# A change to a kernel

A Trainium2 kernel in raw Bass. Each change is traced through the code before it is run; then its result is given, and at the end why.

## The inputs

From the reference program:

~~~python
kernel_name = 'mk_xattn_ffn_d1_seqx_r8_34cb50'
~~~

The reference program's inputs, by name, type and shape:

~~~text
x: float32 [4, 256, 256]
ctx_1024: float32 [4, 256, 128]
L0_xattn_in_proj_w: float32 [256, 128]
L0_xattn_conv_w: float32 [256, 4]
L0_xattn_conv_b: float32 [256]
L0_xattn_x_proj_w: float32 [40, 256]
L0_xattn_dt_proj_w: float32 [256, 8]
L0_xattn_dt_proj_b: float32 [256]
L0_xattn_A_log: float32 [256, 16]
L0_xattn_D: float32 [256]
L0_ffn_gate_w: float32 [1024, 256]
L0_ffn_gate_b: float32 [1024]
L0_ffn_val_w: float32 [1024, 256]
L0_ffn_val_b: float32 [1024]
L0_ffn_out_w: float32 [256, 1024]
L0_ffn_out_b: float32 [256]
~~~

## The kernel

This version passes the check below. Parts that the changes do not touch are left out, as marked.

~~~python
from contextlib import ExitStack
import concourse.bass as bass
from concourse import mybir
F32 = mybir.dt.float32
BF16 = mybir.dt.bfloat16
I32 = mybir.dt.int32
ALU = mybir.AluOpType
ACT = mybir.ActivationFunctionType
AX = mybir.AxisListType
P = 128
B, L, DM, DI = 4, 256, 128, 256
G, BG = 2, 2
EH, LB = DI // P, L // P
NS, DR, TAPS = 16, 8, 4
GT = BG * LB
W = BG * L
HID = 4 * DI
HT = HID // P
BANK = 512
CH = HID // BANK
MAGIC = 12582912.0
RSQRT_SEED = float(0x5F3759DF)
# ... lines 23 to 38 stand in the diff
        order += [f"gate{g}{t}{c}" for t in range(GT) for c in range(CH)]
        order += [f"val{g}{t}{c}" for t in range(GT) for c in range(CH)]
        for t in range(GT):
            order += [f"gt{g}{t}{k}" for k in range(CH)] + [f"out{g}{t}"]
    return {name: (i % 2, i // 2) for i, name in enumerate(order)}
def block_program(nc, x, ctx, in_proj_w, conv_w, conv_b, x_proj_w, dt_proj_w, dt_proj_b, A_log, D,
# ... lines 45 to 47 left out
    with stack:
        def sb(name, shape, dt=F32):
            return stack.enter_context(nc.sbuf_tensor(name, shape, dt))
        def pb(name, shape, dt=F32):
            return stack.enter_context(nc.psum_tensor(name, shape, dt))
        def sem(name):
# ... lines 54 to 60 stand in the diff
        convw = sb("convw", [P, EH, TAPS])
        convb = sb("convb", [P, EH])
        xproj = sb("xproj", [DR + 2 * NS, DI])
        dtw = sb("dtw", [P, EH, DR])
# ... lines 65 to 68 left out
        gw = wstage[:, 0].rearrange("p (t d) -> p t d", t=HT)
        vw = wstage[:, 1].rearrange("p (t d) -> p t d", t=HT)
        ow = wstage[:, 2].rearrange("p (t h) -> p t h", t=EH)
        gbias = sb("gbias", [SPLIT, HID])
        vbias = sb("vbias", [SPLIT, HID])
        obias = sb("obias", [P, DI])
        wtap = sb("wtap", [P, TAPS, EH, DM])
# ... lines 76 to 101 stand in the diff
        xhat = sb("xhat", [P, B * LB, DI])
        szT = sb("szT", [P, G, GT, DI])
        wabs = sb("wabs", [P, 4])
        wgam = sb("wgam", [P, 4])
        wrec = sb("wrec", [P, 4])
        junk = xhat[:].rearrange("p t d -> p (t d)")
# ... lines 108 to 110 left out
        grow = sb("grow", [SPLIT, HID], BF16)
        vrow = sb("vrow", [SPLIT, HID], BF16)
        bpart = wtapT[:].rearrange("p k h e -> p (k h e)").bitcast(BF16)[0:SPLIT].rearrange("p (m n) -> p m n", m=2)
# ... lines 114 to 119 left out
        acol = sb("acol", [SPLIT, W], BF16)
        qT = sb("qT", [P, 2, W], BF16)
        gv = wstage[:, 0:2].rearrange("p a b -> p (a b)").rearrange("p (t h) -> p t h", t=GT)
# ... lines 123 to 130 stand in the diff
        s_x = [sem(f"x_loaded{g}") for g in range(G)]
        s_w, s_bias = sem("weights_loaded"), sem("biases_loaded")
        s_out = sem("out_stored")
        s_pool, s_dve, s_act = sem("pool_chain"), sem("dve_chain"), sem("act_chain")
        s_ident, s_const = sem("ident_ready"), sem("constants_ready")
        full = [sem(f"work_full{i}") for i in range(2)]
        read = [sem(f"work_read{i}") for i in range(2)]
        s_wtap = sem("wtap_ready")
        s_xhat = sem("xhat_ready")
        s_cparts = sem("cparts_ready")
        s_expln = sem("exp_and_ln_ready")
# ... lines 142 to 148 stand in the diff
        s_wst = sem("wstate_ready")
        s_ysum = sem("ysum_steps")
        s_gated = sem("ysum_read")
        s_wabs, s_wrec, s_wmag, s_wclip = (sem(n) for n in ("wabs_ready", "wrec_ready", "wmag_ready", "wclip_ready"))
        s_bpool, s_bact = sem("bias_pool_steps"), sem("bias_act_steps")
        s_x1, s_x1b = sem("x1_ready"), sem("x1b_ready")
        s_apart, s_q, s_deq = sem("apart_ready"), sem("q_ready"), sem("dequant_ready")
        s_gq = sem("gq_ready")
        s_fin = sem("fin_ready")
        block = stack.enter_context(nc.Block())
        def wait_full(eng, name):
            bank, k = TILE[name]
            eng.wait_ge(full[bank], k + 1)
            return work[bank]
        def release(ins, name):
            ins.then_inc(read[TILE[name][0]], 1)
        def wait_read(eng, name):
            bank, k = TILE[name]
# ... lines 167 to 174 stand in the diff
                sp.dma_start(ctx_in[:, g * GT:(g + 1) * GT], ctx_v[:, g * GT:(g + 1) * GT]).then_inc(s_ctx[g], 16)
            for g in range(G):
                sp.dma_start(x_in[:, g * GT:(g + 1) * GT], x_v[:, g * GT:(g + 1) * GT]).then_inc(s_x[g], 16)
            sp.dma_start(gw, gate_w.rearrange("(t p) d -> p t d", p=P)).then_inc(s_w, 16)
            sp.dma_start(vw, val_w.rearrange("(t p) d -> p t d", p=P)).then_inc(s_w, 16)
            sp.dma_start(ow, out_w.rearrange("(t p) d -> p t d", p=P)).then_inc(s_w, 16)
            row = lambda v, n: v.rearrange("(a n) -> a n", a=1).to_broadcast([n, v.shape[0]])
            sp.dma_start(gbias[:], row(gate_b, SPLIT)).then_inc(s_bias, 16)
            sp.dma_start(vbias[:], row(val_b, SPLIT)).then_inc(s_bias, 16)
            sp.dma_start(obias[:], row(out_b, P)).then_inc(s_bias, 16)
            out_v = out.rearrange("b (c p) d -> p (b c) d", p=P)
            for k in range(G * GT):
                sp.wait_ge(s_fin, k + 1)
                sp.dma_start(out_v[:, k], fin[:, k % GT]).then_inc(s_out, 16)
            sp.wait_ge(s_out, 16 * G * GT)
        @block.gpsimd
        def _(pool):
            done = [0]
            def link(ins):
                done[0] += 1
                ins.then_inc(s_pool, 1)
                pool.wait_ge(s_pool, done[0])
# ... lines 197 to 233 stand in the diff
                    v = w.rearrange("p a b -> p (a b)")
                    nc.gpsimd.tensor_scalar(v, v, MAGIC + 1.0, MAGIC - 1.0, ALU.min, ALU.max).then_inc(s_wclip, 1)
            def scale_biases():
                pool.wait_ge(s_bias, 48)
                pool.wait_ge(s_wrec, 1)
                for m, v in enumerate((gbias, vbias)):
                    nc.gpsimd.tensor_scalar(v[:], v[:], wrec[0:SPLIT, m:m + 1], 1.0,
                                            ALU.mult, ALU.mult).then_inc(s_bpool, 1)
            def bias_rest(k):
                for m, v in enumerate((gbias, vbias)):
                    pool.wait_ge(s_bact, 2 * k + m + 1)
                    nc.gpsimd.tensor_tensor(v[:], v[:], bpart[:, m], ALU.subtract).then_inc(s_bpool, 1)
            def residual(g):
# ... lines 247 to 250 left out
                    last = nc.gpsimd.tensor_tensor(x1b[:, t], x1[:, t], obias[:], ALU.add)
# ... lines 252 to 258 stand in the diff
                        clip_weights()
# ... lines 260 to 267 left out
        def _(act):
            done = [0]
            def link(ins):
# ... lines 271 to 276 stand in the diff
                             (dtb, dt_proj_b.rearrange("(h p) -> p h", p=P)),
                             (alog, A_log.rearrange("(h p) k -> p h k", p=P)),
                             (dskip, D.rearrange("(h p) -> p h", p=P))):
# ... lines 280 to 297 stand in the diff
                    release(nc.scalar.activation(u[:, g, eh], t[:], ACT.Silu, bias=convb[:, eh:eh + 1]), f"xc{g}{eh}")
            def projections(g):
                t = wait_full(act, f"proj{g}")
# ... lines 301 to 309 stand in the diff
                    act.wait_ge(s_du, EH * (g - 1) + eh + 1)
                nc.scalar.activation(mag[:, eh], t[:], ACT.Abs, bias=dtb[:, eh:eh + 1])
                release(nc.scalar.activation(pre[:, eh], t[:], ACT.Identity, bias=dtb[:, eh:eh + 1]), f"pre{g}{eh}")
            def exp_ln(g, eh):
# ... lines 314 to 323 stand in the diff
                release(nc.scalar.activation(szT[:, g, b * LB:(b + 1) * LB].rearrange("p c e -> p (c e)"), t[:],
                                             ACT.Silu), f"z{k}")
            def decays(i):
                g, j = divmod(i, UNITS)
# ... lines 328 to 351 stand in the diff
                if m < 2:
                    dst = (gwT, vwT)[m][:, k // 2, (k % 2) * BANK:(k % 2 + 1) * BANK]
# ... lines 354 to 367 stand in the diff
                release(nc.scalar.activation(acol[:], t[0:SPLIT, :], ACT.Copy), name)
                for k in range(2):
                    t = wait_full(act, f"q{g}{k}")
                    release(nc.scalar.activation(qT[:, :, k * 2 * P:(k + 1) * 2 * P],
                                                 t[:].rearrange("p (d t) -> p d t", d=2), ACT.Copy, bias=-MAGIC),
                            f"q{g}{k}")
            def ffn_silu(g, t, c):
# ... lines 375 to 378 left out
                release(nc.scalar.activation(gv[:, t, c * BANK:(c + 1) * BANK], bank[:], ACT.Silu,
                                             scale=gam[:, 2, t:t + 1]), name)
            def ffn_hidden(g, step):
                t, k = divmod(step, 3)
                if k == CH:
                    return
                name = f"gt{g}{t}{k}"
                bank = wait_full(act, name)
                release(nc.scalar.activation(gT[:, t % 2, 4 * k:4 * k + 4].rearrange("p h t -> p (h t)"), bank[:],
                                             ACT.Copy, bias=-MAGIC), name)
            act.wait_ge(s_small, 16 * 6)
            channels(0)
# ... lines 391 to 439 stand in the diff
            for k in range(12):
                ffn_hidden(1, k)
        @block.vector
        def _(dve):
            done = [0]
            def link(ins):
                done[0] += 1
                ins.then_inc(s_dve, 1)
                dve.wait_ge(s_dve, done[0])
# ... lines 449 to 460 left out
            def normalise(dst, src, tiles):
# ... lines 462 to 466 left out
                link(last)
                rsqrt(nv[:, 1, 0:tiles], mv[:, 0:tiles, 1], tiles)
                for t in range(tiles):
# ... lines 470 to 484 stand in the diff
            def split_c(g):
                wait_read(dve, f"proj{g}")
                dve.wait_ge(s_const, 1)
                link(nc.vector.tensor_copy(split_hi[:], proj[:]))
                nc.vector.tensor_copy(cparts[32:64, g], split_hi[32:64])
                link(nc.vector.tensor_tensor(proj[64:CROW], proj[64:CROW], split_hi[64:CROW], ALU.subtract))
                link(nc.vector.tensor_copy(split_mid[64:CROW], proj[64:CROW]))
                nc.vector.tensor_copy(cparts[64:96, g], split_mid[64:96])
                link(nc.vector.tensor_tensor(proj[96:CROW], proj[96:CROW], split_mid[96:CROW], ALU.subtract))
# ... lines 494 to 502 stand in the diff
                link(nc.vector.tensor_tensor(delta[:, g, eh], t, lnw[:, eh], ALU.add))
# ... lines 504 to 520 stand in the diff
                if g:
                    dve.wait_ge(s_x1b, g)
                for b in range(BG):
                    wait_read(dve, f"z{BG * g + b}")
                v = x1.rearrange("p t e -> p (t e)")
                ins = nc.vector.tensor_tensor(v, ysum[:].rearrange("p t e -> p (t e)"),
# ... lines 527 to 532 left out
            def weight_scales():
                t = wait_full(dve, "wsum")
                release(nc.vector.tensor_scalar(wgam[:, 0:3], t[:, 0:3], 1.0 / (DI * HID), FLOOR, ALU.mult, ALU.max),
                        "wsum")
                wait_read(dve, "wsum")
                nc.vector.reciprocal(wrec[:, 0:3], wgam[:, 0:3]).then_inc(s_wrec, 1)
# ... lines 539 to 542 left out
            def ffn_input(g):
# ... lines 544 to 552 left out
                for t in range(GT):
                    nc.vector.tensor_scalar(hn[:, t], hn[:, t], gam[:, 1, t:t + 1], MAGIC,
                                            ALU.mult, ALU.add).then_inc(s_q, 1)
# ... lines 556 to 564 left out
            def ffn_value(g, t, c):
                name = f"val{g}{t}{c}"
                bank = wait_full(dve, name)
                wait_read(dve, f"gate{g}{t}{c}")
                v = gv[:, t, c * BANK:(c + 1) * BANK]
                release(nc.vector.scalar_tensor_tensor(v, bank[:], gam[:, 3, t:t + 1], v, ALU.mult, ALU.mult), name)
            def ffn_quantise(g, t):
                wait_read(dve, f"val{g}{t}{CH - 1}")
# ... lines 573 to 577 left out
                nc.vector.tensor_scalar(gv[:, t], gv[:, t], gam[:, 6, t:t + 1], MAGIC,
                                        ALU.mult, ALU.add).then_inc(s_gq, 1)
            def ffn_output(g, t):
                name = f"out{g}{t}"
                bank = wait_full(dve, name)
                dve.wait_ge(s_x1b, g + 1)
                if g:
                    dve.wait_ge(s_out, 16 * (GT * (g - 1) + GT))
                ins = nc.vector.scalar_tensor_tensor(fin[:, t], bank[:, 0:DI], gam[:, 7, t:t + 1], x1b[:, t],
                                                     ALU.mult, ALU.add)
# ... lines 588 to 605 stand in the diff
                scan(UNITS + j)
                if j:
                    weigh(UNITS + j - 1)
# ... lines 609 to 623 stand in the diff
                for c in range(CH):
# ... lines 625 to 629 left out
        def _(pe):
            def work_tile(name):
                bank, k = TILE[name]
                if k:
                    pe.wait_ge(read[bank], k)
                return work[bank]
            def fill(ins, name):
                ins.then_inc(full[TILE[name][0]], 1)
# ... lines 638 to 653 stand in the diff
                    t = work_tile(name)
                for eh in range(EH):
                    pe.wait_ge(s_wtap, EH * k + eh + 1)
                    o = ((k % 2) * EH + eh) * P
# ... lines 658 to 670 stand in the diff
                    wait_read(pe, "conv1")
                wait_read(pe, f"ctx{g}")
# ... lines 673 to 679 left out
            def project(g):
                name = f"proj{g}"
                t = work_tile(name)
                if g == 0:
                    wait_read(pe, "xproj")
                for eh in range(EH):
                    wait_read(pe, f"xc{g}{eh}")
# ... lines 687 to 699 stand in the diff
                wait_read(pe, f"proj{g}")
                if g == 0:
                    wait_read(pe, "dtw")
                fill(nc.tensor.matmul(t[:], lhsT=dtwT[:, eh], rhs=proj[0:DR], start=True, stop=True), name)
            def gates(k):
                name = f"z{k}"
                t = work_tile(name)
                pe.wait_ge(s_xhat, 1)
                for sb_ in range(LB):
                    for lb in range(LB):
# ... lines 710 to 722 stand in the diff
                                            rhs=ident[:], start=start and k % LB == 0, stop=True,
                                            is_transpose=True, skip_group_check=True)
                return last
            def skips(g):
                if g:
                    pe.wait_ge(s_gated, g)
# ... lines 729 to 756 stand in the diff
                fill(nc.tensor.matmul(t[:, 0:3], lhsT=ones[:], rhs=wabs[:, 0:3], start=True, stop=True), "wsum")
            def weight_rows(m, k):
                name = f"w{'gvo'[m]}{k}"
                t = work_tile(name)
                pe.wait_ge(s_wclip, m + 1)
                for b in range(4):
                    if m < 2:
                        src = (gw, vw)[m][:, (k % 2) * 4 + b, (k // 2) * P:(k // 2 + 1) * P]
                    else:
                        src = ow[:, b % 2, (2 * k + b // 2) * P:(2 * k + b // 2 + 1) * P]
                    last = turn(t[:, b * P:(b + 1) * P], src)
                fill(last, name)
# ... lines 769 to 784 left out
            def ffn_product(g, t, c, kind):
                name = f"{kind}{g}{t}{c}"
                bank = work_tile(name)
                if t == 0 and c == 0 and kind == "gate":
                    wait_read(pe, f"q{g}1")
                    wait_read(pe, "wv3")
                    pe.wait_ge(s_bact, 6)
                wT, rows = (gwT, grow) if kind == "gate" else (vwT, vrow)
# ... lines 793 to 798 left out
            def ffn_hidden(g, t, k):
                name = f"gt{g}{t}{k}"
                bank = work_tile(name)
                pe.wait_ge(s_gq, GT * g + t + 1)
                for h in range(4):
                    last = turn(bank[:, h * P:(h + 1) * P], gv[:, t, (4 * k + h) * P:(4 * k + h + 1) * P])
                fill(last, name)
            def ffn_output(g, t):
                name = f"out{g}{t}"
                bank = work_tile(name)
                wait_read(pe, f"gt{g}{t}{CH - 1}")
                for h in range(HT):
                    last = nc.tensor.matmul(bank[:, 0:DI], lhsT=gT[:, t % 2, h], rhs=owT[:, h], start=h == 0,
                                            stop=h == HT - 1)
                fill(last, name)
# ... lines 814 to 825 stand in the diff
                        ffn_output(g, t)
            convolve(0)
# ... lines 828 to 863 stand in the diff
_INS = ["x", "ctx_1024", "L0_xattn_in_proj_w", "L0_xattn_conv_w", "L0_xattn_conv_b", "L0_xattn_x_proj_w",
# ... lines 865 to 880 left out
~~~

## The check

Each version is built for the chip and then run in the instruction-level simulator with its race detector on. The run must end, and the outputs must be finite and agree with the reference within bounds. A version can fail by a data race, a semaphore race, a deadlock, NaN or inf, wrong values, a read of memory that it has not written, or a refusal by the build. The simulator fills memory that was never written with NaN and refuses most reads of bytes that still belong to an earlier tile. The race detector takes semaphore waits and drains, with what follows from them, as order. Queue order serves between TensorE's matmuls and transposes, except in the row-tile case below; on another engine it does not order a compute instruction's write after an earlier compute instruction's read, whatever the distance. It also counts as data races, when nothing orders them, two engines on one PSUM bank and 32-partition quadrant, reads included; two matmuls from different row tiles of one tiling mode into one bank and quadrant; and two Pool instructions in which different Q7 cores both read or both write the same 16 partitions, the cores being counted from each operand's start partition. A wait on an engine's compute instruction covers its earlier compute instructions. Most reads of SBUF or PSUM bytes last written under another tensor's name are refused, padding included.

## Change 1, to the kernel above

~~~diff
--- before.py
+++ after.py
@@ -23,16 +23,16 @@
 EPS = 1e-5
 FLOOR = 1e-5
 QMAX = 127.0
-ND = 11
+NDR = 3
 NST = 3
-NG = 4
+NWS = 4
 UNITS = NS * EH
-CROW = 112
+CROW = P
+BIAS_AT = (20, 21, 25, 26, 30, 31)
 SPLIT = 96
 def work_tiles():
-    order = ["xproj", "dtw", "conv0", "conv1", "ctx0", "ctx1", "xc00", "xc01", "proj0", "b0",
-             "pre00", "pre01", "xc10", "xc11", "z0", "z1", "z2", "z3", "du00", "du01",
-             "proj1", "b1", "pre10", "pre11", "du10", "du11", "wsum"]
+    order = ["ctx0", "conv0", "conv1", "xproj", "dtw", "xc00", "xc01", "proj0", "pre00", "pre01",
+             "ctx1", "xc10", "xc11", "z0", "z1", "z2", "z3", "proj1", "pre10", "pre11", "wsum"]
     order += [f"w{m}{k}" for m in "gvo" for k in range(4)]
     for g in range(G):
         order += [f"acol{g}", f"q{g}0", f"q{g}1"]
@@ -54,7 +54,8 @@
             return stack.enter_context(nc.semaphore(name))
         ident = sb("ident", [P, P])
         ones = sb("ones", [P, P])
-        sel = sb("sel", [CROW, NS, P], BF16)
+        pick = sb("pick", [CROW, 2 * NS], BF16)
+        sel = sb("sel", [CROW, 2 * NS, P], BF16)
         ctx_in = sb("ctx_in", [P, B * LB, DM])
         x_in = sb("x_in", [P, B * LB, DI])
         inproj = sb("inproj", [P, EH, DM])
@@ -76,26 +77,23 @@
         wtapT = sb("wtapT", [P, TAPS, EH, P])
         ctxT = sb("ctxT", [P, G, BG, L + TAPS - 1])
         xpM = sb("xpM", [P, EH, CROW])
-        xpB = sb("xpB", [P, EH, NS])
         dtwT = sb("dtwT", [DR, EH, P])
         u = sb("u", [P, G, EH, W])
         proj = sb("proj", [CROW, W])
         split_hi = sb("split_hi", [CROW, W], BF16)
         split_mid = sb("split_mid", [CROW, W], BF16)
         cparts = sb("cparts", [CROW, G, W], BF16)
-        bcol = sb("bcol", [P, G, GT, NS])
+        bsb = sb("bsb", [P, 2, W])
         pre = sb("pre", [P, 2, W])
         mag = sb("mag", [P, 2, W])
         lnw = sb("lnw", [P, 2, W])
         delta = sb("delta", [P, G, EH, W])
-        du = sb("du", [P, 2, W])
-        duL = sb("duL", [P, G, GT, DI])
+        du = sb("du", [P, G, EH, W])
         aneg = sb("aneg", [P, EH, NS])
         skip = sb("skip", [P, G, EH, W])
-        decay = sb("decay", [P, ND, W])
-        drive_l = sb("drive_l", [P, 2, GT, DI])
+        drive = sb("drive", [P, NDR, EH, W])
         state = sb("state", [P, NST, W])
-        wstate = sb("wstate", [P, NG, W])
+        wstate = sb("wstate", [P, NWS, W])
         stats = sb("stats", [P, B * LB, 6])
         mv = sb("mv", [P, B * LB, 2])
         nv = sb("nv", [P, 4, B * LB])
@@ -123,8 +121,9 @@
         gT = sb("gT", [P, 2, HT, P], BF16)
         fin = wtap[:].rearrange("p k h e -> p (k h e)").rearrange("p (t d) -> p t d", t=GT)
         work = [pb(f"work{i}", [P, BANK]) for i in range(2)]
-        drive = [pb(f"drive{i}", [P, BANK]) for i in range(2)]
-        cwide = [pb(f"cwide{i}", [P, BANK]) for i in range(2)]
+        decay = [pb(f"decay{i}", [P, BANK]) for i in range(2)]
+        bwide = pb("bwide", [P, BANK])
+        cwide = pb("cwide", [P, BANK])
         ysum = pb("ysum", [P, GT, DI])
         s_first, s_small = sem("in_proj_and_taps_loaded"), sem("small_inputs_loaded")
         s_ctx = [sem(f"ctx_loaded{g}") for g in range(G)]
@@ -142,7 +141,9 @@
         s_du = sem("du_ready")
         s_skip = sem("skip_ready")
         s_decay = sem("decay_ready")
-        s_drive_l = sem("drive_l_ready")
+        s_forget = sem("first_decays_zero")
+        s_sel = sem("selector_ready")
+        s_bwide, s_bsb = sem("bwide_ready"), sem("bsb_ready")
         s_drive = sem("drive_ready")
         s_scan = sem("scan_done")
         s_cwide = sem("cwide_ready")
@@ -167,8 +168,6 @@
             eng.wait_ge(read[bank], k + 1)
         @block.sync
         def _(sp):
-            sp.dma_start(inproj[:], in_proj_w.rearrange("(h p) d -> p h d", p=P)).then_inc(s_first, 16)
-            sp.dma_start(convw[:], conv_w.rearrange("(h p) k -> p h k", p=P)).then_inc(s_first, 16)
             ctx_v = ctx.rearrange("b (c p) d -> p (b c) d", p=P)
             x_v = x.rearrange("b (c p) d -> p (b c) d", p=P)
             for g in range(G):
@@ -197,37 +196,31 @@
             link(nc.gpsimd.memset(ident[:], 0.0))
             nc.gpsimd.affine_select(out=ident[:], in_=ident[:], compare_op=ALU.not_equal, fill=1.0, base=0,
                                     pattern=[[-1, P]], channel_multiplier=1).then_inc(s_ident, 1)
-            nc.gpsimd.memset(ones[:], 1.0)
             nc.gpsimd.memset(xpM[:], 0.0)
             nc.gpsimd.memset(ctxT[:, :, :, 0:TAPS - 1], 0.0)
+            link(nc.gpsimd.memset(pick[:], 0.0))
+            for j in range(1, 4):
+                link(nc.gpsimd.affine_select(out=pick[:], in_=pick[:], compare_op=ALU.not_equal, fill=1.0,
+                                             base=-32 * j, pattern=[[-1, 2 * NS]], channel_multiplier=1))
+            nc.gpsimd.memset(ones[:], 1.0)
             nc.gpsimd.memset(apart[:], 0.0)
-            nc.gpsimd.memset(cparts[:], 0.0)
-            nc.gpsimd.memset(decay[:].rearrange("p n (b l) -> p (n b) l", b=BG)[:, :, 0:1], 0.0)
-            link(nc.gpsimd.memset(sel[:], 0.0))
-            for j in range(1, 4):
-                last = nc.gpsimd.affine_select(out=sel[:], in_=sel[:], compare_op=ALU.not_equal, fill=1.0,
-                                               base=-32 * j, pattern=[[-1, NS], [0, P]], channel_multiplier=1)
-                if j < 3:
-                    link(last)
-            last.then_inc(s_const, 1)
-            pool.wait_ge(s_small, 16 * 6)
-            for g in range(G):
+            nc.gpsimd.memset(cparts[:], 0.0).then_inc(s_const, 1)
+            def skip_terms(g):
                 for eh in range(EH):
                     wait_read(pool, f"xc{g}{eh}")
                     nc.gpsimd.tensor_scalar(skip[:, g, eh], u[:, g, eh], dskip[:, eh:eh + 1], 1.0,
                                             ALU.mult, ALU.mult).then_inc(s_skip, 1)
-            def scan_drive(g, n):
-                i = g * NS + n
-                if n == 0:
-                    wait_read(pool, f"b{g}")
-                    wait_read(pool, f"du{g}0")
-                    wait_read(pool, f"du{g}1")
-                if i >= 2:
-                    pool.wait_ge(s_drive, EH * (i - 1))
-                for t in range(GT):
-                    last = nc.gpsimd.tensor_scalar(drive_l[:, i % 2, t], duL[:, g, t], bcol[:, g, t, n:n + 1],
-                                                   1.0, ALU.mult, ALU.mult)
-                last.then_inc(s_drive_l, 1)
+            pool.wait_ge(s_small, 16 * 6)
+            skip_terms(0)
+            def scan_drive(m):
+                if m % NS == 0:
+                    pool.wait_ge(s_du, EH * (m // NS + 1))
+                pool.wait_ge(s_bsb, m + 1)
+                if m >= NDR:
+                    pool.wait_ge(s_scan, EH * (m - NDR + 1))
+                nc.gpsimd.tensor_tensor(drive[:, m % NDR], du[:, m // NS],
+                                        bsb[:, m % 2].unsqueeze(1).to_broadcast([P, EH, W]),
+                                        ALU.mult).then_inc(s_drive, 1)
             def clip_weights():
                 for m, w in enumerate((gw, vw, ow)):
                     pool.wait_ge(s_wmag, m + 1)
@@ -252,7 +245,9 @@
                 last.then_inc(s_x1b, 1)
             for g in range(G):
                 for n in range(NS):
-                    scan_drive(g, n)
+                    scan_drive(g * NS + n)
+                    if g == 0 and n == 4:
+                        skip_terms(1)
                     if g == 0 and n == 8:
                         scale_biases()
                     if g == 0 and n == 9:
@@ -271,6 +266,8 @@
                 done[0] += 1
                 ins.then_inc(s_act, 1)
                 act.wait_ge(s_act, done[0])
+            act.dma_start(inproj[:], in_proj_w.rearrange("(h p) d -> p h d", p=P)).then_inc(s_first, 16)
+            act.dma_start(convw[:], conv_w.rearrange("(h p) k -> p h k", p=P)).then_inc(s_first, 16)
             for dst, src in ((xproj, x_proj_w),
                              (dtw, dt_proj_w.rearrange("(h p) k -> p h k", p=P)),
                              (convb, conv_b.rearrange("(h p) -> p h", p=P)),
@@ -280,18 +277,19 @@
                 with nc.allow_non_contiguous_dma(reason="a few hundred numbers"):
                     act.dma_start(dst[:], src).then_inc(s_small, 16)
             act.wait_ge(s_const, 1)
-            t = wait_full(act, "xproj")
-            v = t[:, 0:EH * 64].rearrange("p (h k) -> p h k", h=EH)
-            nc.scalar.activation(xpM[:, :, 0:DR], v[:, :, 0:DR], ACT.Copy)
-            for j in range(1, 4):
-                nc.scalar.activation(xpM[:, :, 32 * j:32 * j + NS], v[:, :, DR + NS:DR + 2 * NS], ACT.Copy)
-            release(nc.scalar.activation(xpB[:], v[:, :, DR:DR + NS], ACT.Copy), "xproj")
-            t = wait_full(act, "dtw")
-            release(nc.scalar.activation(dtwT[:], t[0:DR, 0:EH * P].rearrange("p (h e) -> p h e", h=EH), ACT.Copy), "dtw")
+            nc.scalar.activation(sel[:], pick[:].unsqueeze(2).to_broadcast([CROW, 2 * NS, P]),
+                                 ACT.Copy).then_inc(s_sel, 1)
             for k in range(2):
                 t = wait_full(act, f"conv{k}")
                 release(nc.scalar.activation(wtapT[:, 2 * k:2 * k + 2].rearrange("p k h e -> p (k h e)"), t[:],
                                              ACT.Copy), f"conv{k}")
+            t = wait_full(act, "xproj")
+            v = t[:, 0:EH * 64].rearrange("p (h k) -> p h k", h=EH)
+            for j in range(1, 4):
+                nc.scalar.activation(xpM[:, :, 32 * j:32 * j + 2 * NS], v[:, :, DR:DR + 2 * NS], ACT.Copy)
+            release(nc.scalar.activation(xpM[:, :, 0:DR], v[:, :, 0:DR], ACT.Copy), "xproj")
+            t = wait_full(act, "dtw")
+            release(nc.scalar.activation(dtwT[:], t[0:DR, 0:EH * P].rearrange("p (h e) -> p h e", h=EH), ACT.Copy), "dtw")
             def channels(g):
                 for eh in range(EH):
                     t = wait_full(act, f"xc{g}{eh}")
@@ -301,9 +299,6 @@
                 if g:
                     act.wait_ge(s_cparts, g)
                 release(nc.scalar.activation(proj[:], t[0:CROW, :], ACT.Copy), f"proj{g}")
-                t = wait_full(act, f"b{g}")
-                release(nc.scalar.activation(bcol[:, g].rearrange("p t n -> p (t n)"), t[:, 0:GT * NS], ACT.Copy),
-                        f"b{g}")
             def pre_delta(g, eh):
                 t = wait_full(act, f"pre{g}{eh}")
                 if g:
@@ -314,10 +309,11 @@
                 wait_read(act, f"pre{g}{eh}")
                 link(nc.scalar.activation(mag[:, eh], mag[:, eh], ACT.Exp, scale=-1.0))
                 nc.scalar.activation(lnw[:, eh], mag[:, eh], ACT.Ln, bias=1.0).then_inc(s_expln, 1)
-            def du_rows(g, eh):
-                t = wait_full(act, f"du{g}{eh}")
-                release(nc.scalar.activation(duL[:, g, :, eh * P:(eh + 1) * P],
-                                             t[:].rearrange("p (t e) -> p t e", t=GT), ACT.Copy), f"du{g}{eh}")
+            def spread_b(m):
+                act.wait_ge(s_bwide, m + 1)
+                if m >= 2:
+                    act.wait_ge(s_drive, m - 1)
+                nc.scalar.activation(bsb[:, m % 2], bwide[:], ACT.Copy).then_inc(s_bsb, 1)
             def gates(k):
                 t = wait_full(act, f"z{k}")
                 g, b = divmod(k, BG)
@@ -328,24 +324,25 @@
                 n, eh = divmod(j, EH)
                 if j < EH:
                     act.wait_ge(s_du, EH * g + eh + 1)
-                if i >= ND:
-                    act.wait_ge(s_scan, i - ND + 1)
-                v = decay[:, i % ND].rearrange("p (b l) -> p b l", b=BG)
+                if i == 0:
+                    act.wait_ge(s_forget, 1)
+                if i >= 2:
+                    act.wait_ge(s_scan, i - 1)
+                v = decay[i % 2][:].rearrange("p (b l) -> p b l", b=BG)
                 d = delta[:, g, eh].rearrange("p (b l) -> p b l", b=BG)
                 nc.scalar.activation(v[:, :, 1:L], d[:, :, 1:L], ACT.Exp,
                                      scale=aneg[:, eh, n:n + 1]).then_inc(s_decay, 1)
-            def weight_sums():
-                act.wait_ge(s_w, 48)
-                for m, w in enumerate((gw, vw, ow)):
-                    if m:
-                        act.wait_ge(s_wabs, m)
-                    nc.scalar.activation(junk[:], w.rearrange("p a b -> p (a b)"), ACT.Abs,
-                                         accum_out=wabs[:, m:m + 1]).then_inc(s_wabs, 1)
-            def weight_rounds():
+            def weight_sum(m):
+                if m == 0:
+                    act.wait_ge(s_w, 48)
+                else:
+                    act.wait_ge(s_wabs, m)
+                nc.scalar.activation(junk, (gw, vw, ow)[m].rearrange("p a b -> p (a b)"), ACT.Abs,
+                                     accum_out=wabs[:, m:m + 1]).then_inc(s_wabs, 1)
+            def weight_round(m):
                 act.wait_ge(s_wrec, 1)
-                for m, w in enumerate((gw, vw, ow)):
-                    v = w.rearrange("p a b -> p (a b)")
-                    nc.scalar.activation(v, v, ACT.Copy, bias=MAGIC, scale=wrec[:, m:m + 1]).then_inc(s_wmag, 1)
+                v = (gw, vw, ow)[m].rearrange("p a b -> p (a b)")
+                nc.scalar.activation(v, v, ACT.Copy, bias=MAGIC, scale=wrec[:, m:m + 1]).then_inc(s_wmag, 1)
             def weight_rows(m, k):
                 name = f"w{'gvo'[m]}{k}"
                 t = wait_full(act, name)
@@ -354,14 +351,14 @@
                 else:
                     dst = owT[:, 2 * k:2 * k + 2].rearrange("p h d -> p (h d)")
                 release(nc.scalar.activation(dst, t[:], ACT.Copy, bias=-MAGIC), name)
-            def bias_part(k):
-                for m, (v, rows) in enumerate(((gbias, grow), (vbias, vrow))):
-                    act.wait_ge(s_bpool, 2 * k + m + 1)
-                    r = slice(32 * k, 32 * k + 32)
-                    last = nc.scalar.activation(rows[r], v[r], ACT.Copy)
-                    if k < 2:
-                        last = nc.scalar.activation(bpart[:, m], v[:], ACT.Copy)
-                    last.then_inc(s_bact, 1)
+            def bias_part(k, m):
+                v, rows = ((gbias, grow), (vbias, vrow))[m]
+                act.wait_ge(s_bpool, 2 * k + m + 1)
+                r = slice(32 * k, 32 * k + 32)
+                last = nc.scalar.activation(rows[r], v[r], ACT.Copy)
+                if k < 2:
+                    last = nc.scalar.activation(bpart[:, m], v[:], ACT.Copy)
+                last.then_inc(s_bact, 1)
             def ffn_columns(g):
                 name = f"acol{g}"
                 t = wait_full(act, name)
@@ -391,49 +388,51 @@
             projections(0)
             pre_delta(0, 0)
             pre_delta(0, 1)
-            channels(1)
-            for k in range(B):
-                gates(k)
+            nc.scalar.preload_act_table_set("natural_log_exp_and_others")
             link(nc.scalar.activation(aneg[:], alog[:], ACT.Exp))
             link(nc.scalar.activation(aneg[:], aneg[:], ACT.Copy, scale=-1.0))
             exp_ln(0, 0)
             exp_ln(0, 1)
-            du_rows(0, 0)
-            du_rows(0, 1)
+            spread_b(0)
+            spread_b(1)
             for j in range(UNITS):
                 decays(j)
-                if j == 4:
-                    weight_sums()
+                if j == 1:
+                    channels(1)
+                    for k in range(B):
+                        gates(k)
+                    spread_b(2)
+                if j % EH == 0 and j:
+                    spread_b(j // EH + 2)
+                if j == 6:
+                    projections(1)
                 if j == 8:
-                    projections(1)
                     pre_delta(1, 0)
+                if j == 9:
                     exp_ln(1, 0)
-                if j == 9:
+                if j == 10:
                     pre_delta(1, 1)
+                if j == 11:
                     exp_ln(1, 1)
-                if j in (14, 15):
-                    du_rows(1, j - 14)
-                if j == 18:
-                    weight_rounds()
-                if j == 20:
-                    bias_part(0)
-                if j == 26:
-                    bias_part(1)
-                if j == 31:
-                    bias_part(2)
+                if j in (4, 5, 7):
+                    weight_sum(min(j - 4, 2))
+                if j in (15, 16, 17):
+                    weight_round(j - 15)
                 if 19 <= j < 31:
                     weight_rows((j - 19) // 4, (j - 19) % 4)
+                if j in BIAS_AT:
+                    bias_part(*divmod(BIAS_AT.index(j), 2))
             for j in range(UNITS):
                 decays(UNITS + j)
-                if j == 9:
+                if j % EH == 0 and UNITS + j < 2 * UNITS - 2 * EH:
+                    spread_b((UNITS + j) // EH + 2)
+                if j == 2:
                     ffn_columns(0)
-                if j == 14:
+                if j == 6:
                     for k in range(GT * CH):
                         ffn_silu(0, k // CH, k % CH)
-                if j >= 28:
-                    ffn_hidden(0, j - 28)
-            for k in range(4, 12):
-                ffn_hidden(0, k)
+                if 17 <= j < 29:
+                    ffn_hidden(0, j - 17)
             ffn_columns(1)
             for k in range(GT * CH):
                 ffn_silu(1, k // CH, k % CH)
@@ -470,15 +469,19 @@
                     last = nc.vector.tensor_scalar(dst[:, t], src[:, t], mv[:, t, 0:1], nv[:, 1, t:t + 1],
                                                    ALU.subtract, ALU.mult)
                 return last
+            for t in decay:
+                last = nc.vector.memset(t[:].rearrange("p (b l) -> p b l", b=BG)[:, :, 0:1], 0.0)
+            last.then_inc(s_forget, 1)
             dve.wait_ge(s_first, 32)
             for k in range(TAPS):
                 for eh in range(EH):
                     nc.vector.tensor_scalar(wtap[:, k, eh], inproj[:, eh], convw[:, eh, k:k + 1], None,
                                             ALU.mult).then_inc(s_wtap, 1)
-            for g in range(G):
+            def context(g):
                 t = wait_full(dve, f"ctx{g}")
                 release(nc.vector.tensor_copy(ctxT[:, g, :, TAPS - 1:],
                                               t[:].rearrange("p (b l) -> p b l", b=BG)), f"ctx{g}")
+            context(0)
             for g in range(G):
                 dve.wait_ge(s_x[g], 16)
             normalise(xhat, x_in, B * LB).then_inc(s_xhat, 1)
@@ -494,9 +497,7 @@
                 nc.vector.tensor_copy(cparts[96:CROW, g], proj[96:CROW]).then_inc(s_cparts, 1)
             def deltas(g, eh):
                 dve.wait_ge(s_expln, EH * g + eh + 1)
-                t = du[:, eh]
-                if g:
-                    wait_read(dve, f"du{g - 1}{eh}")
+                t = du[:, g, eh]
                 link(nc.vector.tensor_scalar(t, mag[:, eh], 1.0, -1.0, ALU.add, ALU.add))
                 link(nc.vector.tensor_tensor(t, t, mag[:, eh], ALU.subtract))
                 link(nc.vector.scalar_tensor_tensor(t, pre[:, eh], 0.0, t, ALU.max, ALU.subtract))
@@ -504,17 +505,17 @@
                 nc.vector.tensor_tensor(t, delta[:, g, eh], u[:, g, eh], ALU.mult).then_inc(s_du, 1)
             def scan(i):
                 dve.wait_ge(s_decay, i + 1)
-                dve.wait_ge(s_drive, i + 1)
+                dve.wait_ge(s_drive, i // EH + 1)
                 if i >= NST:
                     dve.wait_ge(s_wst, i - NST + 1)
-                nc.vector.tensor_tensor_scan(state[:, i % NST], decay[:, i % ND], drive[i % 2][:], 0.0,
+                nc.vector.tensor_tensor_scan(state[:, i % NST], decay[i % 2][:], drive[:, i // EH % NDR, i % EH], 0.0,
                                              ALU.mult, ALU.add).then_inc(s_scan, 1)
             def weigh(i):
                 dve.wait_ge(s_scan, i + 1)
                 dve.wait_ge(s_cwide, i // EH + 1)
-                if i >= NG:
-                    dve.wait_ge(s_ysum, i - NG + 1)
-                nc.vector.tensor_tensor(wstate[:, i % NG], state[:, i % NST], cwide[i // EH % 2][:],
+                if i >= NWS:
+                    dve.wait_ge(s_ysum, i - NWS + 1)
+                nc.vector.tensor_tensor(wstate[:, i % NWS], state[:, i % NST], cwide[:],
                                         ALU.mult).then_inc(s_wst, 1)
             def gate_and_add(g):
                 dve.wait_ge(s_ysum, UNITS * (g + 1))
@@ -588,18 +589,19 @@
                 ins.then_inc(s_fin, 1)
                 dve.wait_ge(s_fin, g * GT + t + 1)
                 release(nc.vector.tensor_copy(nv[:, 0, 0:1], nv[:, 0, 0:1]), name)
+            split_c(0)
             deltas(0, 0)
             deltas(0, 1)
-            split_c(0)
+            context(1)
             for j in range(UNITS):
                 scan(j)
                 if j:
                     weigh(j - 1)
-                if j in (8, 9):
-                    deltas(1, j - 8)
-                if j == 10:
+                if j == 8:
                     split_c(1)
-                if j == 13:
+                if j in (11, 13):
+                    deltas(1, (j - 11) // 2)
+                if j == 12:
                     weight_scales()
             weigh(UNITS - 1)
             for j in range(UNITS):
@@ -609,15 +611,14 @@
                 if j == 0:
                     gate_and_add(0)
                     ffn_input(0)
-                if 13 <= j < 21:
-                    t, c = divmod(j - 13, CH)
+                if 9 <= j < 17:
+                    t, c = divmod(j - 9, CH)
                     ffn_value(0, t, c)
                     if c == CH - 1:
                         ffn_quantise(0, t)
-                if j >= 24 and (j - 24) % 3 == 0:
-                    ffn_output(0, (j - 24) // 3)
+                if j >= 20 and j % 3 == 2:
+                    ffn_output(0, (j - 20) // 3)
             weigh(2 * UNITS - 1)
-            ffn_output(0, 3)
             gate_and_add(1)
             ffn_input(1)
             for t in range(GT):
@@ -638,16 +639,15 @@
             def turn(dst, src, **flags):
                 return nc.tensor.matmul(dst, lhsT=src, rhs=ident[0:src.shape[0], 0:src.shape[0]], start=True,
                                         stop=True, is_transpose=True, **flags)
+            def context(g):
+                name = f"ctx{g}"
+                t = work_tile(name)
+                pe.wait_ge(s_ctx[g], 16)
+                for k in range(GT):
+                    last = turn(t[:, k * P:(k + 1) * P], ctx_in[:, g * GT + k])
+                fill(last, name)
             pe.wait_ge(s_ident, 1)
-            pe.wait_ge(s_small, 16 * 6)
-            t = work_tile("xproj")
-            for eh in range(EH):
-                last = turn(t[:, eh * 64:eh * 64 + DR + 2 * NS], xproj[:, eh * P:(eh + 1) * P])
-            fill(last, "xproj")
-            t = work_tile("dtw")
-            for eh in range(EH):
-                last = turn(t[0:DR, eh * P:(eh + 1) * P], dtw[:, eh])
-            fill(last, "dtw")
+            context(0)
             for k in range(TAPS):
                 name = f"conv{k // 2}"
                 if k % 2 == 0:
@@ -658,13 +658,15 @@
                     last = turn(t[:, o:o + P], wtap[:, k, eh])
                 if k % 2:
                     fill(last, name)
-            for g in range(G):
-                name = f"ctx{g}"
-                t = work_tile(name)
-                pe.wait_ge(s_ctx[g], 16)
-                for k in range(GT):
-                    last = turn(t[:, k * P:(k + 1) * P], ctx_in[:, g * GT + k])
-                fill(last, name)
+            pe.wait_ge(s_small, 16 * 6)
+            t = work_tile("xproj")
+            for eh in range(EH):
+                last = turn(t[:, eh * 64:eh * 64 + DR + 2 * NS], xproj[:, eh * P:(eh + 1) * P])
+            fill(last, "xproj")
+            t = work_tile("dtw")
+            for eh in range(EH):
+                last = turn(t[0:DR, eh * P:(eh + 1) * P], dtw[:, eh])
+            fill(last, "dtw")
             def convolve(g):
                 if g == 0:
                     pe.wait_ge(s_const, 1)
@@ -687,13 +689,6 @@
                     last = nc.tensor.matmul(t[0:CROW, :], lhsT=xpM[:, eh], rhs=u[:, g, eh], start=eh == 0,
                                             stop=eh == EH - 1)
                 fill(last, name)
-                name = f"b{g}"
-                t = work_tile(name)
-                for k in range(GT):
-                    for eh in range(EH):
-                        last = nc.tensor.matmul(t[:, k * NS:(k + 1) * NS], lhsT=u[:, g, eh, k * P:(k + 1) * P],
-                                                rhs=xpB[:, eh], start=eh == 0, stop=eh == EH - 1)
-                fill(last, name)
             def pre_delta(g, eh):
                 name = f"pre{g}{eh}"
                 t = work_tile(name)
@@ -710,13 +705,6 @@
                         o = lb * DI + sb_ * P
                         last = turn(t[:, o:o + P], xhat[:, k * LB + sb_, lb * P:(lb + 1) * P])
                 fill(last, name)
-            def du_rows(g, eh):
-                name = f"du{g}{eh}"
-                t = work_tile(name)
-                pe.wait_ge(s_du, EH * g + eh + 1)
-                for k in range(GT):
-                    last = turn(t[:, k * P:(k + 1) * P], du[:, eh, k * P:(k + 1) * P])
-                fill(last, name)
             def add_to_y(src, g, eh, start):
                 for k in range(GT):
                     last = nc.tensor.matmul(ysum[:, k, eh * P:(eh + 1) * P], lhsT=src[:, k * P:(k + 1) * P],
@@ -729,28 +717,34 @@
                 for eh in range(EH):
                     pe.wait_ge(s_skip, EH * g + eh + 1)
                     add_to_y(skip[:, g, eh], g, eh, eh == 0)
-            def drive_step(i):
-                g, j = divmod(i, UNITS)
-                n, eh = divmod(j, EH)
-                pe.wait_ge(s_drive_l, g * NS + n + 1)
-                if i >= 2:
-                    pe.wait_ge(s_scan, i - 1)
-                for k in range(GT):
-                    last = turn(drive[i % 2][:, k * P:(k + 1) * P],
-                                drive_l[:, (g * NS + n) % 2, k, eh * P:(eh + 1) * P])
-                last.then_inc(s_drive, 1)
-                if eh == 0:
-                    m = i // EH
-                    if n == 0:
-                        pe.wait_ge(s_cparts, g + 1)
-                    if m >= 2:
-                        pe.wait_ge(s_wst, EH * (m - 1))
-                    nc.tensor.matmul(cwide[m % 2][:], lhsT=sel[:, n], rhs=cparts[:, g], start=True,
-                                     stop=True).then_inc(s_cwide, 1)
+            def spread_b(m):
+                if m % NS == 0:
+                    pe.wait_ge(s_cparts, m // NS + 1)
+                if m == 0:
+                    pe.wait_ge(s_sel, 1)
+                if m:
+                    pe.wait_ge(s_bsb, m)
+                nc.tensor.matmul(bwide[:], lhsT=sel[:, m % NS], rhs=cparts[:, m // NS], start=True,
+                                 stop=True).then_inc(s_bwide, 1)
+            def spread_c(m):
+                if m:
+                    pe.wait_ge(s_wst, EH * m)
+                nc.tensor.matmul(cwide[:], lhsT=sel[:, NS + m % NS], rhs=cparts[:, m // NS], start=True,
+                                 stop=True).then_inc(s_cwide, 1)
             def sum_step(i):
                 g, j = divmod(i, UNITS)
                 pe.wait_ge(s_wst, i + 1)
-                add_to_y(wstate[:, i % NG], g, j % EH, False).then_inc(s_ysum, 1)
+                add_to_y(wstate[:, i % NWS], g, j % EH, False).then_inc(s_ysum, 1)
+            def scan_step(i):
+                m = i // EH
+                if i % EH == 0 and m + 2 < G * NS:
+                    spread_b(m + 2)
+                if i % EH == 0 and m:
+                    spread_c(m)
+                if i == UNITS + 1:
+                    skips(1)
+                if i:
+                    sum_step(i - 1)
             def weight_sum():
                 t = work_tile("wsum")
                 pe.wait_ge(s_wabs, 3)
@@ -814,12 +808,16 @@
             def ffn_step(g, j):
                 if j == 2:
                     ffn_columns(g)
-                if 4 <= j < 20:
-                    kind = "gate" if j < 12 else "val"
-                    t, c = divmod((j - 4) % 8, CH)
-                    ffn_product(g, t, c, kind)
-                if j >= 20:
-                    t, k = divmod(j - 20, 3)
+                if j == 5:
+                    ffn_product(g, 0, 0, "gate")
+                    ffn_product(g, 0, 1, "gate")
+                if j == 6:
+                    for k in range(2, GT * CH):
+                        ffn_product(g, k // CH, k % CH, "gate")
+                if 8 <= j < 16:
+                    ffn_product(g, (j - 8) // CH, j % CH, "val")
+                if 16 <= j < 28:
+                    t, k = divmod(j - 16, 3)
                     if k < 2:
                         ffn_hidden(g, t, k)
                     else:
@@ -828,36 +826,27 @@
             project(0)
             pre_delta(0, 0)
             pre_delta(0, 1)
+            context(1)
+            spread_b(0)
+            spread_c(0)
+            spread_b(1)
             convolve(1)
             for k in range(B):
                 gates(k)
-            du_rows(0, 0)
-            du_rows(0, 1)
             skips(0)
             for j in range(UNITS):
-                drive_step(j)
-                if j >= 2:
-                    sum_step(j - 2)
-                if j == 2:
+                scan_step(j)
+                if j == 4:
                     project(1)
-                if j in (3, 4):
-                    pre_delta(1, j - 3)
-                if j in (10, 11):
-                    du_rows(1, j - 10)
-                if j == 12:
+                if j in (6, 7):
+                    pre_delta(1, j - 6)
+                if j == 9:
                     weight_sum()
-                if 16 <= j < 28:
-                    weight_rows((j - 16) // 4, (j - 16) % 4)
-            drive_step(UNITS)
-            drive_step(UNITS + 1)
-            sum_step(UNITS - 2)
-            sum_step(UNITS - 1)
-            skips(1)
-            for j in range(2, UNITS):
-                drive_step(UNITS + j)
-                sum_step(UNITS + j - 2)
+                if 17 <= j < 29:
+                    weight_rows((j - 17) // 4, (j - 17) % 4)
+            for j in range(UNITS):
+                scan_step(UNITS + j)
                 ffn_step(0, j)
-            sum_step(2 * UNITS - 2)
             sum_step(2 * UNITS - 1)
             for j in range(2, UNITS):
                 ffn_step(1, j)
~~~

### Trace

1. Hunks in order.
- Constants: ND and NG go; NDR=3, NWS=4, CROW=128 and BIAS_AT are set; `work_tiles` is reordered and loses b*, du*.
- SBUF: pick, a doubled sel, bsb, a G-deep du and drive (3 slots) come; xpB, bcol, duL, drive_l and the SBUF decay go.
- PSUM: decay[2], bwide, one cwide.
- Semaphores: s_forget, s_sel, s_bwide, s_bsb.
- SP/ACT: the inproj and convw loads move to ACT.
- Pool: pick is built, skip terms are split, scan_drive becomes a product.
- ACT: sel spread, spread_b, decays into PSUM, new placements.
- DVE: decay column memsets, context split, new operands and placements.
- PE: context, spread_b, spread_c, scan_step, new ffn_step placements.

2. Space. PSUM: work 2, decay 2, bwide 1, cwide 1, ysum 4·256·4 B = 2 banks, which makes 8, exactly full. SBUF per partition: removed decay 22528, drive_l 8192, duL 8192; added sel 4096, bsb 4096, du 4096, drive 12288. That shrinks it.

3. Selector. `base=-32 * j, pattern=[[-1, 2 * NS]]` puts 1 at row 32j+i, column i, for j=1..3. xpM columns 32j..32j+31 take v[DR:DR+32], so B is i=0..15 and C is 16..31. PE uses `sel[:, m % NS]` and `sel[:, NS + m % NS]`, which match. Rows 0..31 of pick and cparts are zero by memset. Each in-place select is linked. ACT waits s_const before reading pick, and PE waits s_sel. Parts of cparts: hi at 32:64, mid at 64:96, rest at 96:128. Subtractions start at partitions 64 and 96 with 64 and 32 rows, which is legal, and three bf16 parts keep the value.

4. Tile order against PE order. ctx0(0,0), conv0(1,0), conv1(0,1), xproj(1,1), dtw(0,2), xc00(1,2), xc01(0,3), proj0(1,3), pre00(0,4), pre01(1,4), ctx1(0,5), xc10(1,5), xc11(0,6), z0..z3, proj1(1,8), pre10(0,9), pre11(1,9), wsum(0,10). PE issues exactly this. conv1 needs read[0]>=1, given by `context(0)` on DVE after the eight wtap writes, which PE does not hold up.

5. Decay in PSUM. DVE memsets column 0 of both halves in both banks, then s_forget; ACT waits it at i=0. ACT writes only 1:L, so zeros persist. `act.wait_ge(s_scan, i - 1)` at i=2 asks 1, meaning scan(0) released bank 0; at i=63 it asks 62, meaning scan(61). ACT and DVE therefore never share a decay bank. The scan takes one PSUM input (decay) and one SBUF input (drive), so the one-PSUM-input limit in the Trainium skill's PSUM page holds. The weigh product likewise has only cwide there.

6. bwide and bsb. PE spread_b(m) waits s_bsb>=m, so bwide m-1 was copied. ACT spread_b(m) waits s_drive>=m-1, so drive(m-2) finished reading that slot. ACT calls: 0, 1, then 2 at j=1, 3 at j=2, up to 17 at j=30, 18 at unit 32, 31 at unit 58. PE: 0, 1, then m+2 up to 31. Counts agree. Group 1 uses wait s_cparts>=2 at m=16.

7. cwide. spread_c(m) waits s_wst>=2m, so weigh(2m-1) is done. weigh(2m) wants s_cwide 2m+1. DVE order scan(2m), weigh(2m-1), scan(2m+1), weigh(2m) allows this.

8. Drive ring. drive(3) waits s_scan>=2, drive(31) waits 58: slot free. The scan waits s_drive>=i//2+1. The product is SBUF-only on Pool, [P,2,512] against a broadcast, all starting at partition 0. It reads du[:, g] after s_du 2 or 4, and bsb after s_bsb m+1. du now has a slot per group.

9. Could the start deadlock? ACT: pre_delta(0), exp_ln(0), spread_b(0), spread_b(1), decays(0). DVE: split_c(0), deltas(0), context(1). PE: pre01, context(1), spread_b(0) after cparts, spread_c(0), spread_b(1) after bsb 1, convolve(1) after the ctx1 read. ACT j=1 then takes xc10, xc11, z0..z3, and spread_b(2), which PE issues in scan_step(0) after skips(0). Pool's skip_terms(0) needs only the xc0 reads. No cycle.

10. Group 1 preparation. project(1) is after PE step 4; ACT reads it at 6 after s_cparts 1; PE pre10 and pre11 follow steps 6 and 7; ACT takes them at 8 and 10, exp_ln at 9 and 11; DVE split_c(1) at 8, deltas(1) at 11 and 13. Every consumer follows its producer. pre_delta waits s_du before mag is rewritten, and PE has read proj for group 0 before ACT's pre waits pass.

11. Weights. junk overwrites xhat at ACT 4; ACT has waited for z3, so PE reads are over. wsum is at PE 9 and DVE 12. Pool waits s_wrec after drive(8), which needs scans only to 12. ACT rounds at 15, 16, 17; Pool clips after drive(9). ACT 16's spread_b(10) wants s_drive 9, present; ACT 18's spread_b(11) wants 10, present. PE rows at 17..28 and ACT rows at 19..30 alternate banks without a cycle.

12. Bias parts: (0,·) at 20, 21; (1,·) at 25, 26; (2,·) at 30, 31. bias_part(1,0) waits s_bpool 3, so bpart 0 was read. The Pool placements of bias_rest and residual are left out. ACT 20 wants s_drive 11 and ACT 26 wants 14, so bias_rest(0) needs n>=10 and bias_rest(1) n>=13. This remains open.

13. Group boundary. scan_step(32) does spread_c(16) and sum_step(31), giving ysum 32; DVE's gate_and_add(0) follows scan(32). scan_step(33) runs skips(1) after s_gated, then sum_step(32). skip_terms(1) ran at n=4. Order holds.

14. FFN 0. Columns at 2 on both sides. Gates 0 and 1 at PE 5, the others after scan_step(38), alternating with ACT's eight silus after decays(38); ACT's spread_b(21) is served by scan_step(38) first. val at PE 8..15, DVE 9..16. Hidden at PE 16, 17, 19, 20, ...; ACT 17, 18, 20, 21. out at PE 18, 21, 24, 27; DVE 20, 23, 26, 29. gt11 at PE 20 needs the out0 read at DVE 20, which needs decays(52), weigh(51) and cwide 26 from scan_step(50): all earlier. gT slot 0 is rewritten only after gt20, queued behind out0. scan_step(63) sums 62, and the final call sums 63.

15. `preload_act_table_set` is a builder call about which the Trainium skill does not say anything; the set itself exists with exp and ln.

16. Weighing. No printed line yields a race, a missing write or a cycle. The riskiest new access is ACT's write into the decay banks beside DVE's scan, closed by `act.wait_ge(s_scan, i - 1)` with `s_forget`. The residual risk is the hidden Pool placement of bias_rest against the shorter rings, which would show as a deadlock. The forecast is a pass.

Verdict before the run: it passes the check (chance of passing: 80 in 100).

### Result

The version passed the check.

## Why change 1 passed

A near version deadlocked:

~~~text
DeadlockException: Deadlock detected!
simulate(): machine quiescent with 8 timeline(s) still parked — deadlock:
  Core 0: ACT waits for PE, PE waits for ACT.
  Core 0: ACT is stuck at I-295 (EventSemaphore, just before kernel.py:313): bwide_ready (Sem127) is 2 and must be >= 3. PE I-1764 (Matmult, kernel.py:724) would add 1, but comes 28 instructions after I-1730, where PE is stuck; 29 more instructions would add to it.
  Core 0: PE is stuck at I-1730 (EventSemaphore, just before kernel.py:637): work_read1 (Sem117) is 5 and must be >= 6. ACT I-305 (Activation, kernel.py:293) would add 1, but comes 7 instructions after I-295, where ACT is stuck; 41 more instructions would add to it.
[cut]
~~~

From that version to this one (the hunks that bear on the fault; 3 others are left out):

~~~diff
--- before.py
+++ after.py
@@ -206,10 +206,11 @@
             nc.gpsimd.memset(apart[:], 0.0)
             nc.gpsimd.memset(cparts[:], 0.0).then_inc(s_const, 1)
-            pool.wait_ge(s_small, 16 * 6)
-            for g in range(G):
+            def skip_terms(g):
                 for eh in range(EH):
                     wait_read(pool, f"xc{g}{eh}")
                     nc.gpsimd.tensor_scalar(skip[:, g, eh], u[:, g, eh], dskip[:, eh:eh + 1], 1.0,
                                             ALU.mult, ALU.mult).then_inc(s_skip, 1)
+            pool.wait_ge(s_small, 16 * 6)
+            skip_terms(0)
             def scan_drive(m):
                 if m % NS == 0:
@@ -246,4 +247,6 @@
                 for n in range(NS):
                     scan_drive(g * NS + n)
+                    if g == 0 and n == 4:
+                        skip_terms(1)
                     if g == 0 and n == 8:
                         scale_biases()
@@ -395,10 +398,11 @@
             for j in range(UNITS):
                 decays(j)
-                if j % EH == 0:
-                    spread_b(j // EH + 2)
-                if j == 2:
+                if j == 1:
                     channels(1)
                     for k in range(B):
                         gates(k)
+                    spread_b(2)
+                if j % EH == 0 and j:
+                    spread_b(j // EH + 2)
                 if j == 6:
                     projections(1)
~~~

The easiest place to break is the start of ACT's group 0 loop. PE queues `spread_b(0)`, `spread_b(1)`, `convolve(1)`, the four `gates(k)` and `skips(0)`. Only then does `scan_step(0)` issue `spread_b(2)`. ACT must therefore release xc10, xc11, z0 and z1 before it asks for `bwide` 3. Here `if j == 1:` runs `channels(1)` and the gates, and then `spread_b(2)`.

The near version called `spread_b(j // EH + 2)` at j = 0, with `channels(1)` at j = 2. Its message shows both ends. ACT wants `bwide_ready` 3 and sees 2. PE wants `work_read1` 6 and sees 5. By `work_tiles`, z0 is bank 1, k = 6. The five reads are conv0, xproj, xc00, proj0 and pre01, and the sixth is xc10's, which stood behind ACT's wait.

The deciding rule comes from the code and the message: each engine's waits block its later instructions, so a release queued behind a wait cannot feed that wait.

A second cycle is readable in the near code but was not run. Pool waited for both groups' xc reads before `scan_drive(0)`, while `decays(2)` needs `scan(0)` and so the first drive. `skip_terms(1)` at n = 4, or `channels(1)` at j = 1, removes it.

On a chip. No chip run of this version is shown, and a pass in the simulator leaves that open.

The trace in hindsight. The forecast was right. Step 9 decided it: it puts xc10, xc11 and z0 to z3 before `spread_b(2)` on ACT, and `spread_b(2)` after `skips(0)` on PE. Step 4's tile map supplies z0's bank 1, k = 6. One step holds a false number: step 7 says that weigh(2m) wants `s_cwide` 2m+1, but `dve.wait_ge(s_cwide, i // EH + 1)` asks m+1, which the one increment in each `spread_c(m)` supplies; the order that step 7 gives still holds. Recounted and holding: the `s_scan` thresholds 1 and 62, the drive ring's 2 and 58, `spread_b(31)` at unit 58, and gt11 behind out0 on bank 0. Step 12 rested on left-out Pool lines, and step 15 on an undescribed builder call; the result settles both for the simulator only. Step 9 did not spell out that moving `spread_b(2)` before `channels(1)` closes the cycle.

To carry over. When in-order engines share a two-bank work ring and a wide operand is prefetched, list each engine's queue up to the first prefetch. Check that every tile release the producer needs stands before the consumer's wait for that prefetch.
